# A change to a kernel

A Trainium2 kernel in raw Bass. Each change is traced through the code before it is run; then its result is given, and at the end why.

## The inputs

The reference program's inputs, by name, type and shape:

~~~text
x: float32 [3125, 256]
src: int32 [53125]
dst: int32 [53125]
L0_gnn_W: float32 [256, 256]
L0_gnn_b: float32 [256]
L0_gnn_alpha: float32 [1]
L0_mix_w_qkv: float32 [256, 768]
L0_mix_b_qkv: float32 [768]
L0_mix_kln_g: float32 [32]
L0_mix_kln_b: float32 [32]
L0_mix_vln_g: float32 [32]
L0_mix_vln_b: float32 [32]
L0_mix_w1: float32 [256, 256]
L0_mix_b1: float32 [256]
L0_mix_w2: float32 [256, 256]
L0_mix_b2: float32 [256]
L0_ffn_Wr: float32 [256, 8]
L0_ffn_br: float32 [8]
L0_ffn_W1: float32 [8, 256, 256]
L0_ffn_b1: float32 [8, 256]
L0_ffn_g1: float32 [8, 256]
L0_ffn_be1: float32 [8, 256]
L0_ffn_m1: float32 [8, 256]
L0_ffn_v1: float32 [8, 256]
L0_ffn_W2: float32 [8, 256, 256]
L0_ffn_b2: float32 [8, 256]
L0_ffn_g2: float32 [8, 256]
L0_ffn_be2: float32 [8, 256]
L0_ffn_m2: float32 [8, 256]
L0_ffn_v2: float32 [8, 256]
L0_ffn_Wo: float32 [8, 256, 256]
L0_ffn_bo: float32 [8, 256]
~~~

## The kernel

This version passes the check below. Parts that the changes do not touch are left out, as marked.

~~~python
import numpy as np
import concourse.bass as bass
from concourse import mybir
from contextlib import ExitStack
N, D, E = 3125, 256, 53125
P = 112
NT = 28
NP = P * NT
TG = 4
NG = NT // TG
GN = TG * P
LAST = N - (NT - 1) * P
EXP = 8
# ... lines 14 to 20 left out
KV_PEEL, KV_BODY, KV_LOOP = 4, 8, 2
KV_REST = KV_PEEL + KV_BODY * KV_LOOP
# ... lines 23 to 29 stand in the diff
LN_EPS, BN_EPS = 1e-5, 1e-3
O_WT, O_KV, O_W1, O_W2, O_WR, O_WQ = 0, 256, 768, 1024, 1280, 1288
# ... lines 32 to 35 left out
def build(nc, x_d, edges_d, wffn_d, bn_d, wsm_d, col_d, row_d, bo_d, out_d):
# ... lines 37 to 40 left out
    ds = bass.ds
    table_d = nc.dram_tensor("table_d", [NP, 2 * D], f16).ap()
    base_d = nc.dram_tensor("base_d", [NP, D], f32).ap()
# ... lines 44 to 49 stand in the diff
            return where.enter_context(nc.sbuf_tensor(name, shape, dt))
        def sem(name):
            return ctx.enter_context(nc.semaphore(name))
# ... lines 53 to 58 left out
        ident = sb("ident", [128, 128], f32)
# ... lines 60 to 63 left out
        wrs = sb("wrs", [128, 2, 2, EXP], f32r)
# ... lines 65 to 71 stand in the diff
        epsc = sb("epsc", [128, 1], f32)
# ... lines 73 to 78 left out
        pro = ExitStack()
# ... lines 80 to 110 left out
        fb_e = sb("fb_e", [EP, 2], i32, pro)
        fb_g = sb("fb_g", [EP, 2 * D], f16, pro)
        fb_o = sb("fb_o", [EP, P], f16, pro)
        fb_d = sb("fb_d", [EP, 1], f32, pro)
# ... lines 115 to 120 stand in the diff
        t2 = sb("t2", [128, 2, GN], f32)
        x2T = sb("x2T", [128, 2, 2, GN], f32r)
# ... lines 123 to 129 stand in the diff
        bst2 = sb("bst2", [P, 6], f32)
# ... lines 131 to 135 left out
        lg = sb("lg", [P, TG, EXP], f32)
# ... lines 137 to 144 stand in the diff
        wlo = sb("wlo", [128, EXP, 3, 2, D], f32r)
        t1 = sb("t1", [128, 2, GN], f32)
        h1 = sb("h1", [128, 2, 2, GN], f32r)
        h2 = sb("h2", [128, 2, 2, GN], f32r)
        B = [ctx.enter_context(nc.psum_tensor(f"bank{i}", [128, 512], f32)) for i in range(8)]
        TRP = [B[0], B[1]]
# ... lines 151 to 157 stand in the diff
        ML = B[7][:P, D + 2 * P:D + 2 * P + TG * EXP]
        S = {n: sem(n) for n in (
            "edges_in nxt_in x_in0 x_in1 x_in2 x_in3 wsm_in col_in row_in bn_in bo_in w_in0 w_in1 w_in2 w_in3 w_in4 w_in5 w_in6 w_in7 "
# ... lines 161 to 177 stand in the diff
        def settle(eng):
            eng.sem_inc(S["settled"], 1)
        def bc_out(ap, n):
            return ap.rearrange("p (o m) -> p o m", o=1).to_broadcast([ap.shape[0], n, ap.shape[1]])
        def bc_in(ap, m):
            return ap.rearrange("p (n o) -> p n o", o=1).to_broadcast([ap.shape[0], ap.shape[1], m])
        A_AT, X_AT, W_AT = (None, 0, 1, 2), (3, 4, 5, 6), 8
        NORM_AT = {2: 0, 3: 1, 5: 2}
        MP_BEFORE = (1, 2, 3, 4, 4, 4, 4, 4, 4)
        def alone(q):
            return isinstance(q, int) and q == 0
        def mt_of(q, t):
            return B[t % 2][:, 0:2 * P] if alone(q) else MT
        def mp_of(q, t):
# ... lines 192 to 197 stand in the diff
        def _(sp):
# ... lines 199 to 205 left out
            sp.dma_start(T["rowv"][:, :], row_d.to_broadcast([128, RW])).then_inc(S["row_in"], 16)
# ... lines 207 to 220 stand in the diff
            sp.dma_start(T["cnt_t"][:, :], cnt_d.rearrange("(t p) -> t p", p=P)).then_inc(S["cnt_in"], 16)
            ef = edges_d.rearrange("e two -> (e two)")
            sp.wait_ge(S["starts_sb"], 1)
            with sp.Fori(0, NT) as t:
                v = sp.value_load(starts[0:1, ds(t, 1)], min_val=0, max_val=E - WIN)
                sp.dma_start(win[:, ds(t, 1), :, :].rearrange("p o s two -> p o (s two)"),
                             ef[ds(v * 2, 2 * WIN)].rearrange("(p o k) -> p o k", p=128, o=1))\
                    .then_inc(S["win_in"], 16)
                sp.wait_ge(S["win_in"], (t + 1) * 16)
                settle(sp)
            def load_base(t, k):
                settle(sp)
                sp.dma_start(bs[:, k, 0, :], base_d[ds(t * P, P), :]).then_inc(S[f"bs_in{k}"], 16)
                sp.dma_start(bs[:, k, 1, :], self_d[ds(t * P, P), :]).then_inc(S[f"bs_in{k}"], 16)
            def load_xg(q):
                settle(sp)
                sp.dma_start(xg[:, :, :, :, :].rearrange("p t h c n -> p t (h c n)").bitcast(f32),
                             xnT_d[ds(q * TG, TG), :, :].rearrange("t p n -> p t n")).then_inc(S["xg_in"], 16)
            sp.sem_inc(S["out_sent"], 1)
            sp.wait_ge(S["base_out"], 64)
            sp.wait_ge(S["own_out"], 64)
            sp.wait_ge(S["fb_over"], 1)
            for k in range(XT):
                sp.wait_ge(S[f"xT_out{k}"], 16 * (NT // XT))
# ... lines 245 to 271 stand in the diff
            def link(ins):
# ... lines 273 to 279 stand in the diff
                          allow_small_or_imprecise_dtypes=True).then_inc(S["consts"], 1)
            pool.iota(tbase[:, :], [[P, NT]], base=0, channel_multiplier=0,
                      allow_small_or_imprecise_dtypes=True).then_inc(S["consts"], 1)
            pool.iota(iotaP[:, :], [[1, P]], base=0, channel_multiplier=0,
                      allow_small_or_imprecise_dtypes=True).then_inc(S["consts"], 1)
            link(pool.memset(ident[:, :], 0.0))
            pool.affine_select(out=ident[:, :], in_=ident[:, :], compare_op=ALU.not_equal, fill=1.0, base=0,
                               pattern=[[-1, 128]], channel_multiplier=1).then_inc(S["consts"], 1)
            link(pool.memset(T["ltri"][:, :], 1.0))
            pool.affine_select(out=T["ltri"][:, :], in_=T["ltri"][:, :], compare_op=ALU.is_gt, fill=0.0, base=0,
                               pattern=[[1, NT]], channel_multiplier=-1).then_inc(S["consts"], 1)
            pool.memset(T["ones"][:, :], 1.0).then_inc(S["consts"], 1)
            pool.memset(T["vsum"][:, :], 0.0).then_inc(S["consts"], 1)
            pool.memset(T["kvn"][:, :, :], 1.0).then_inc(S["consts"], 1)
# ... lines 294 to 296 left out
            pool.memset(fb_z[:, :], 0.0).then_inc(S["consts"], 1)
            pool.memset(T["kvs"][:, :, :], 0.0).then_inc(S["consts"], 1)
            pool.iota(posn[:, :], [[1, EC]], base=0, channel_multiplier=EC,
                      allow_small_or_imprecise_dtypes=True).then_inc(S["consts"], 1)
# ... lines 301 to 321 left out
                pool.tensor_copy(idx[:, k:k + 1, :], win[:, ds(t, 1), :, 0]).then_inc(S["idx_ready"], 1)
# ... lines 323 to 361 left out
            pool.sem_inc(S["fb_over"], 1)
            with pool.Fori(TG // 2, NT // 2 - 1) as i:
                tile_gathers(i * 2, 0)
                tile_gathers(i * 2 + 1, 1)
            tile_gathers(NT - 2, 0)
# ... lines 367 to 373 stand in the diff
                               bias=epsc[:P, :]).then_inc(S["ln_std"], 1)
                act.wait_ge(S["ln_ready"], i + 1)
                with act.Fori(7 * i, 7 * i + 7) as t:
                    act.activation(xn[:, ds(t, 1), :], x_all[:, ds(t, 1), :], ACT.Identity,
                                   bias=T["nmr"][:, ds(t, 1)], scale=T["rstd"][:, ds(t, 1)])\
                        .then_inc(S["xn_ready"], 1)
            act.wait_ge(S["xn_ready"], NT)
            act.wait_ge(S["bsc_ready"], 2)
# ... lines 382 to 387 stand in the diff
            act.activation(T["cnt_ab"][:, :], CNT[:CA, 0:CB], ACT.Copy).then_inc(S["cnt_sb"], 1)
            act.wait_ge(S["wkv_ready"], 2)
            act.activation(wkv[:, 0, :, :], wsm[:, :, O_KV:O_KV + 512], ACT.Copy).then_inc(S["wrest_hi"], 1)
            act.activation(T["sq"][0:33, :].bitcast(f32r), T["bkv"][:, :], ACT.Copy).then_inc(S["wrest_hi"], 1)
            act.activation(bkvs[0:32, :], T["bkv"][0:32, :], ACT.Copy).then_inc(S["wrest_hi"], 1)
            act.activation(onesr[:, :], T["one33"][:, :], ACT.Copy).then_inc(S["wrest_hi"], 1)
            act.wait_ge(S["deg_sb"], 1)
            act.activation(T["deg"][:, :], T["deg"][:, :], ACT.Sqrt).then_inc(S["deg_sqrt"], 1)
            def table_high(n, slot, used):
# ... lines 397 to 401 left out
                ins.then_inc(S["xs_hi"], 1)
# ... lines 403 to 405 left out
            def kv_copy(t, k):
                after(act, "tr_ps", t - 1)
                act.activation(T["xc"][:, k % 2:k % 2 + 1, :], xn[:, ds(t, 1), :], ACT.Copy).then_inc(S["xc_ready"], 1)
# ... lines 409 to 457 left out
            for c in range(2):
                act.activation(wms[:, 0, c, :], KVP[c][:, 0:D], ACT.Copy).then_inc(S["wm_hi"], 1)
            act.sem_inc(S["pro_over"], 1)
# ... lines 461 to 464 left out
            def weights_high(e):
                act.wait_ge(S[f"w_in{e}"], 16)
                act.activation(whi[:, e, :, :, :], wst[:, :, :, :] if e == 0 else wraw[:, e, :, :, :],
                               ACT.Copy).then_inc(S["w_hi"], 1)
            act.sem_inc(S["l1_act"], 1)
            act.sem_inc(S["l2_act"], 1)
            def expert_relu(l, g, e, after_mlp=False):
# ... lines 472 to 476 left out
                for c in range(2):
                    act.wait_ge(S[name + "_ps"], m * 2 + (c + 1))
                    act.activation(buf[:, c, :], banks[c][:, 0:GN], ACT.Relu, bias=bnbi[:, l, e, c:c + 1],
                                   scale=bnsc[:, l, e, c:c + 1]).then_inc(S[name + "_act"], 1)
# ... lines 481 to 489 stand in the diff
                for c in range(2):
                    act.wait_ge(S["g_ps"], q * 2 + (c + 1))
                    act.activation(t2[:, c, :], H2P[c][:, 0:GN], ACT.Gelu, bias=cm[:, c:c + 1]).then_inc(S["g_act"], 1)
                act.wait_ge(S["g_act"], q * 2 + 2)
                after(act, "mp_ps", q * 8 - 4)
                act.activation(gT[:, 0, :, :], t2[:, :, :], ACT.Copy).then_inc(S["g_hi"], 1)
            def agg_high(q, t):
                after(act, "mp_ps", q * 8 + t if t else q * 8 - 4)
                act.wait_ge(S["mt_ps"], (mt_count(q, A_AT[t]) if t else a0_count(q)) + 1)
                act.activation(aT[:, 0, :, :], mt_of(q, t).rearrange("p (c n) -> p c n", c=2), ACT.Copy)\
                    .then_inc(S["mt_hi"], 1)
            def x2_high(q, t):
                after(act, "l1_ps", q * 16)
                act.wait_ge(S["mt_ps"], mt_count(q, X_AT[t]) + 1)
                act.activation(x2T[:, 0, :, t * P:t * P + P], mt_of(q, t).rearrange("p (c n) -> p c n", c=2), ACT.Copy)\
                    .then_inc(S["mt_hi"], 1)
            def deviation(q, t):
                act.wait_ge(S["var_ready"], q * TG + (t + 1))
                act.activation(sd2[:, t:t + 1], mv2[:, t, 1:2], ACT.Sqrt, bias=epsc[:P, :]).then_inc(S["std_ready"], 1)
            def norm(q, t):
                act.wait_ge(S["nmr_ready"], q * TG + (t + 1))
                act.activation(xn2[:, t, :], x1[:, t, :], ACT.Identity, bias=nm2[:, t:t + 1],
                               scale=rs2[:, t:t + 1]).then_inc(S["xn2_ready"], 1)
# ... lines 513 to 518 stand in the diff
            load_weights(2)
# ... lines 520 to 539 left out
            softmax(0)
# ... lines 541 to 546 stand in the diff
                expert_relu(0, g, 1)
                expert_relu(1, g, 0, prepare)
                expert_high(0, g, 1)
                expert_high(1, g, 0)
                for e in range(1, EXP - 1):
                    if prepare and e in (1, 3, 5):
                        agg_low(q * TG + (e // 2 + 1))
                    expert_relu(0, g, e + 1)
                    if prepare and e == 6:
                        deviation(q, 3)
                    expert_relu(1, g, e)
                    if prepare and e in NORM_AT:
                        norm(q, NORM_AT[e])
                    if prepare and e == 6:
                        x2_high(q, 0)
                    expert_high(0, g, e + 1)
                    if prepare and e == 6:
                        x2_high(q, 1)
                    expert_high(1, g, e)
                    if prepare:
                        if e in (1, 2, 4):
                            deviation(q, e // 2)
                        if e in (1, 3, 5):
                            agg_high(q, e // 2 + 1)
                if prepare:
                    norm(q, 3)
                    x2_high(q, 2)
                if ahead:
                    agg_low(q * TG + TG)
                expert_relu(1, g, EXP - 1)
                if prepare:
                    x2_high(q, 3)
                expert_high(1, g, EXP - 1)
                if prepare:
# ... lines 581 to 590 stand in the diff
            def link(ins):
# ... lines 592 to 602 left out
            def row_scales(i):
# ... lines 604 to 606 left out
                dve.scalar_tensor_tensor(out=T["nmr"][:, w], in0=T["mv"][:, w, 0], scalar=-1.0, in1=T["rstd"][:, w],
                                         op0=ALU.mult, op1=ALU.mult).then_inc(S["ln_ready"], 1)
            def one_hots(c, k):
                after(dve, "one_free", c - 1)
                dve.tensor_tensor(oneA[:, k, :, :], iotaA[:, :, :],
                                  ab_f[:, 0, ds(c * CH, CH)].rearrange("p (o m) -> p o m", o=1)
                                  .to_broadcast([EP, CA, CH]), ALU.is_equal).then_inc(S["one_ready"], 1)
                dve.tensor_tensor(oneB[:, k, :, :], iotaB[:, :, :],
                                  ab_f[:, 1, ds(c * CH, CH)].rearrange("p (o m) -> p o m", o=1)
                                  .to_broadcast([EP, CB, CH]), ALU.is_equal).then_inc(S["one_ready"], 1)
# ... lines 617 to 625 left out
            link(dve.memset(viol[:, :], 0.0))
# ... lines 627 to 633 stand in the diff
            dve.tensor_tensor(viol[:, 0:EC - 1], edg[:, 0:EC - 1, 1], edg[:, 1:EC, 1], ALU.is_gt)
# ... lines 635 to 640 left out
            dve.wait_ge(S["consts"], CONSTS)
# ... lines 642 to 647 left out
            dve.tensor_scalar(T["bntmp"][:, :, :, :], bnv[:, :, 4, :, :], BN_EPS, None, ALU.add).then_inc(S["bn_v"], 1)
# ... lines 649 to 653 left out
            link(dve.tensor_tensor(bnsc[:, :, :, :], T["bntmp"][:, :, :, :], bnv[:, :, 1, :, :], ALU.mult))
            link(dve.tensor_tensor(T["bntmp"][:, :, :, :], bnv[:, :, 0, :, :], bnv[:, :, 3, :, :], ALU.subtract))
# ... lines 656 to 661 stand in the diff
                link(dve.reduce_sum(T["gm"][:, c, :], wv, axis=AX))
                link(dve.tensor_scalar(T["gm"][:, c, :], T["gm"][:, c, :], -1.0 / HC, None, ALU.mult))
                ins = dve.tensor_tensor(wv, wv, bc_in(T["gm"][:, c, :], HC), ALU.add)
# ... lines 665 to 671 left out
            dve.tensor_tensor(T["bkv"][:, :].rearrange("p (h d) -> p h d", d=HC), brow_v, bc_in(T["gb"][:, :], HC),
                              ALU.add).then_inc(S["wkv_ready"], 1)
# ... lines 674 to 851 left out
            dve.sem_inc(S["l1_lo"], 1)
            dve.sem_inc(S["l2_lo"], 1)
# ... lines 854 to 866 left out
            def agg_own(q, t, src):
                if t == 0:
                    after(dve, "mt_ps", mt_count(q - 1, A_AT[3]) + 1)
                else:
                    dve.wait_ge(S["mt_ps"], (mt_count(q, A_AT[t - 1]) if t > 1 else a0_count(q)) + 1)
                dve.wait_ge(S[f"bs_in{t % 2}"], q * 64 + (t // 2 * 32 + 32))
                dve.wait_ge(S["agg_evac"], q * TG + (t + 2))
                dve.scalar_tensor_tensor(out=ag2[:, :], in0=bs[:, t % 2, 1, :], scalar=ro[:, ds(q * TG + t, 1)],
                                         in1=src, op0=ALU.mult, op1=ALU.add).then_inc(S["ag_ready"], 1)
# ... lines 876 to 879 left out
            def agg_cut(q, t):
                dve.wait_ge(S["mt_hi"], q * 8 + (t + 1))
                dve.tensor_tensor(aT[:, 1, :, :], mt_of(q, t).rearrange("p (c n) -> p c n", c=2),
                                  aT[:, 0, :, :].bitcast(f32), ALU.subtract).then_inc(S["mt_lo"], 1)
            def x2_cut(q, t):
                w = slice(t * P, t * P + P)
                dve.wait_ge(S["mt_hi"], q * 8 + (t + 5))
                dve.tensor_tensor(x2T[:, 1, :, w], mt_of(q, t).rearrange("p (c n) -> p c n", c=2),
# ... lines 888 to 893 stand in the diff
                dve.wait_ge(S["st_ready"], q * TG + (t + 1))
                settle(dve)
                dve.bn_aggr(mv2[:, t, :], bst2[:, :]).then_inc(S["var_ready"], 1)
            def scales(q, t):
# ... lines 898 to 900 left out
                dve.scalar_tensor_tensor(out=nm2[:, t:t + 1], in0=mv2[:, t, 0:1], scalar=-1.0, in1=rs2[:, t:t + 1],
                                         op0=ALU.mult, op1=ALU.mult).then_inc(S["nmr_ready"], 1)
            def softmax(q):
# ... lines 904 to 912 left out
                dve.reduce_sum(sm[:, :], lg2[:, :, :], axis=AX).then_inc(S["r_sum"], 1)
                dve.wait_ge(S["r_sum"], q * 2 + 1)
# ... lines 915 to 942 stand in the diff
            mlp(0)
# ... lines 944 to 962 left out
            weights_low(6)
# ... lines 964 to 983 stand in the diff
                        one_hot(q * TG + TG, e - 5)
                    if prepare and e in NORM_AT:
# ... lines 986 to 1007 stand in the diff
                    agg_add(q + 1, 0)
# ... lines 1009 to 1026 stand in the diff
                pe.wait_ge(S["one_ready"], c * 2 + 2)
                for j in range(CH):
                    ins = pe.matmul(CNT[:CA, 0:CB], oneA[:, k, :, j], oneB[:, k, :, j],
                                    start=first and j == 0, stop=last and j == CH - 1, skip_group_check=True)
# ... lines 1031 to 1038 left out
            pe.sem_inc(S["cnt_ps"], 1)
            ones = T["ones"]
            pe.wait_ge(S["consts"], CONSTS)
            pe.wait_ge(S["cnt_in"], 16)
            pe.transpose(CNT[:P, 128:128 + NT], T["cnt_t"][:, :], ident[:NT, :NT]).then_inc(S["cntT_ps"], 1)
# ... lines 1044 to 1078 left out
            def kv_turn(t, k):
# ... lines 1080 to 1084 left out
                if not const or t >= 3:
                    last = const and t - 3 == NT - 1
# ... lines 1087 to 1137 left out
            ins.then_inc(S["wm_ps"], 1)
# ... lines 1139 to 1149 stand in the diff
                    pe.wait_ge(S["mt_lo"], mt_count(g, X_AT[3]) + 1)
                pe.wait_ge(S["w_lo"], e + 1)
                after(pe, "l1_act", m * 2)
                for c in range(2):
# ... lines 1154 to 1158 left out
                    ins.then_inc(S["l1_ps"], 1)
            def layer2(g, e, after_mlp=False):
# ... lines 1161 to 1164 left out
                pe.wait_ge(S["l1_hi"], m + 1)
# ... lines 1166 to 1171 left out
                for c in range(2):
                    w = slice(128 * c, 128 * c + 128)
                    for k in range(2):
                        ins = pe.matmul(H2P[c][:, 0:GN], whi[:, e, 1, k, w], h1[:, 1, k, :], start=False, stop=k == 1)
                    ins.then_inc(S["l2_ps"], 1)
            def layer3(g, e):
# ... lines 1178 to 1192 stand in the diff
                for c in range(2):
                    w = slice(128 * c, 128 * c + 128)
                    for k in range(2):
                        pe.matmul(H2P[c][:, 0:GN], wms[:, 0, k, w], xg[:, :, 0, k, :], start=k == 0, stop=False)
                        pe.matmul(H2P[c][:, 0:GN], wms[:, 0, k, w], xg[:, :, 1, k, :], start=False, stop=False)
                        ins = pe.matmul(H2P[c][:, 0:GN], wms[:, 1, k, w], xg[:, :, 0, k, :], start=False, stop=k == 1)
                    ins.then_inc(S["g_ps"], 1)
            def small_bank(mt, mp):
                after(pe, "mt_lo", mt)
                after(pe, "mp_free", mp)
# ... lines 1203 to 1223 left out
            def project(q, t):
# ... lines 1225 to 1231 left out
                for i, (lhs, at, wts) in enumerate(((gT, w, w2s), (aT, slice(0, P), wgT))):
                    if i and alone(q):
                        pe.wait_ge(S["mt_lo"], t + 1)
# ... lines 1235 to 1238 left out
                ins.then_inc(S["mp_ps"], 1)
# ... lines 1240 to 1248 left out
                ins.then_inc(S["r_ps"], 1)
# ... lines 1250 to 1260 stand in the diff
            for t in range(TG):
# ... lines 1262 to 1268 left out
            layer1(0, 0)
# ... lines 1270 to 1294 stand in the diff
                    if prepare and e in (1, 2, 4):
                        project(q, e // 2)
                    if prepare and e == 6:
                        x2_transpose(q, 0)
                    layer3(g, e - 1)
                    if prepare and e in (1, 3, 5):
                        agg_transpose(q, e // 2 + 1)
                    if prepare and e == 6:
                        x2_transpose(q, 1)
                if ahead:
                    agg(q * TG + TG, 1)
                if prepare:
                    x2_transpose(q, 2)
                layer2(g, EXP - 1)
                if prepare:
                    x2_transpose(q, 3)
                layer3(g, EXP - 2)
                if prepare:
# ... lines 1313 to 1322 stand in the diff
    a = {k: np.asarray(v) for k, v in inputs.items()}
# ... lines 1324 to 1346 left out
~~~

## The check

Each version is built for the chip and then run in the instruction-level simulator with its race detector on. The run must end, and the outputs must be finite and agree with the reference within bounds. A version can fail by a data race, a semaphore race, a deadlock, NaN or inf, wrong values, a read of memory that it has not written, or a refusal by the build. The simulator fills memory that was never written with NaN and refuses most reads of bytes that still belong to an earlier tile.

## Change 1, to the kernel above

~~~diff
--- before.py
+++ after.py
@@ -23,7 +23,7 @@
 UNIT_TURNS = (2, 6)
 XT = 4
 TB_SLOTS = 7
-CONSTS = 16
+CONSTS = 15
 WS = WIN // 128
 US = 8
 SCALE = 2048.0
@@ -44,6 +44,7 @@
     self_d = nc.dram_tensor("self_d", [NP, D], f32).ap()
     xnT_d = nc.dram_tensor("xnT_d", [NT, 128, 4 * P], f32).ap()
     cnt_d = nc.dram_tensor("cnt_d", [NP], f32).ap()
+    wt_d = nc.dram_tensor("wt_d", [3, EXP * TG, P], f32).ap()
     ctx = ExitStack()
     with ctx:
         def sb(name, shape, dt, where=ctx):
@@ -65,7 +66,7 @@
         bnsc = sb("bnsc", [128, 2, EXP, 2], f32)
         bnbi = sb("bnbi", [128, 2, EXP, 2], f32)
         cm = sb("cm", [128, 2], f32)
-        bo4 = sb("bo4", [32, TG, D], f32)
+        bos = sb("bos", [3 * EXP, D], f32r)
         rd = sb("rd", [P, NT], f32)
         ro = sb("ro", [P, NT], f32)
         br_b = sb("br_b", [P, EXP], f32)
@@ -115,6 +116,8 @@
         fb_w = sb("fb_w", [EP, 3, NT], f32, pro)
         fb_z = sb("fb_z", [EP, 512], f16, pro)
         wst = sb("wst", [128, 3, 2, D], f32, pro)
+        bo_f = sb("bo_f", [EXP, D], f32, pro)
+        bo_h = sb("bo_h", [EXP, 2, D], f32r, pro)
         pro.close()
         xg = sb("xg", [128, TG, 2, 2, P], f32r)
         bs = sb("bs", [P, 2, 2, D], f32)
@@ -123,7 +126,8 @@
         gT = sb("gT", [128, 2, 2, GN], f32r)
         x1 = sb("x1", [P, TG, D], f32)
         xb = ags
-        acc = sb("acc", [P, TG, D], f32)
+        ysb = sb("ysb", [128, 2, GN], f32)
+        wb = sb("wb", [128, 2, GN], f32)
         ag1 = sb("ag1", [P, D], f32)
         ag2 = sb("ag2", [P, D], f32)
         aT = sb("aT", [128, 2, 2, P], f32r)
@@ -137,8 +141,8 @@
         lg2 = sb("lg2", [P, TG, EXP], f32)
         mx = sb("mx", [P, TG], f32)
         sm = sb("sm", [P, TG], f32)
-        wn = sb("wn", [P, TG, EXP], f32)
-        wT = sb("wT", [TG * EXP, P], f32)
+        wn = sb("wn", [P, EXP, TG], f32)
+        wT = sb("wT", [EXP * TG, 3, P], f32)
         whi = sb("whi", [128, EXP, 3, 2, D], f32r)
         with ExitStack() as raw:
             wraw = sb("wraw", [128, EXP, 3, 2, D], f32, raw)
@@ -151,7 +155,7 @@
         KVP = [B[2], B[3]]
         KA, KS, CNT, MSC = B[4], B[5], B[6], B[7]
         H1P, H2P = [B[0], B[1]], [B[2], B[3]]
-        YP = [B[4][:P, 0:D], B[4][:P, D:2 * D], B[5][:P, 0:D], B[5][:P, D:2 * D]]
+        YP = [B[4], B[5]]
         AGG = B[6]
         MP = B[7][:P, 0:D]
         MT = B[7][:, D:D + 2 * P]
@@ -161,17 +165,18 @@
             "settled consts pool_link dve_link dve_loop_link "
             "base_mul bsc_ready ln_var ln_std ln_ready xn_ready one_ready one_free cnt_ps cnt_sb cnt_out cnt_in tot_sb cntT_ps "
             "start_ps starts_sb stf_sb flag_ps flag_sb deg_sb deg_sqrt dinv_sb base_out "
-            "xs_hi tb_ready tb_out0 tb_out1 tb_out2 tb_out3 tb_out4 tb_out5 tb_out6 own_out win_in idx_ready "
+            "xs_hi tb_ready tb_out0 tb_out1 tb_out2 tb_out3 tb_out4 tb_out5 tb_out6 own_out win_in idx_ready bo_hi bo_lo "
             "wkv_ready wrest_hi wrest_lo w_hi w_lo bn_v bn_sd bn_ready rT_ps rT_sb wm_ps wm_hi wm_lo pro_over "
             "xc_ready tr_ps xT_hi xT_lo xT_out0 xT_out1 xT_out2 xT_out3 kv_ps sq_ready s2_ready sd_ready kn_ready v_added kv_sum kvs_sb "
             "fb_zero fb_link fb_wt fb_idx fb_gath fb_oh fb_mm fb_sum fb_res fb_scaled fb_add fb_over "
             "gath0 gath1 dl_ready unit_done oh_ready agg_evac alo_ready ag_ready "
             "mt_ps mt_hi mt_lo mp_ps mp_free st_ready var_ready std_ready rs_ready nmr_ready xn2_ready "
             "g_ps g_act g_hi g_lo r_ps r_lg r_max r_sub r_exp r_sum w_ready xg_in bs_in0 bs_in1 "
-            "l1_ps l1_act l1_hi l1_lo l2_ps l2_act l2_hi l2_lo y_ps y_used out_sent"
+            "l1_ps l1_act l1_hi l1_lo l2_ps l2_act l2_mul l2_hi l2_lo "
+            "wt_hi wt_out wb_in0 wb_in1 wr_in wr_used l3_done y_evac held out_sent"
         ).split()}
         block = ctx.enter_context(nc.Block())
-        FROM_ONE = ("l1_act", "l1_lo", "l2_act", "l2_lo", "y_ps", "out_sent")
+        FROM_ONE = ("l1_act", "l1_lo", "l2_act", "l2_lo", "out_sent")
         def after(eng, name, value):
             if not isinstance(value, int) or value > 0:
                 eng.wait_ge(S[name], value + 1 if name in FROM_ONE else value)
@@ -192,6 +197,10 @@
             return B[5][:P, 0:D] if alone(q) and t % 2 else MP
         def mt_count(q, at):
             return q * 9 + (1 + at)
+        def out_count(g):
+            return (g + 1) * 8 + (0 if isinstance(g, int) and g == NG - 1 else 4)
+        def out_of(g, t):
+            return B[t][:P, 0:D] if isinstance(g, int) and g == NG - 1 else MP
         def a0_count(q):
             return 0 if alone(q) else q * 9 - 1
         @block.sync
@@ -207,14 +216,16 @@
             sp.dma_start(T["bn"][:, :, :, :, :], bn_d).then_inc(S["bn_in"], 16)
             sp.dma_start(T["col"][:, :], col_d).then_inc(S["col_in"], 16)
             sp.dma_start(wsm[:, :, :], wsm_d).then_inc(S["wsm_in"], 16)
-            sp.wait_ge(S["consts"], 1)
-            for t in range(TG):
-                sp.dma_start(bo4[EXP * t:EXP * t + EXP, t, :], bo_d).then_inc(S["bo_in"], 16)
+            sp.dma_start(bo_f[:, :], bo_d).then_inc(S["bo_in"], 16)
             sp.dma_start(wst[:, :, :, :], wffn_d[:, 0, :, :, :]).then_inc(S["w_in0"], 16)
             for i in range(4):
                 sp.wait_ge(S["xn_ready"], 7 * i + 7)
                 sp.dma_start(self_d.rearrange("(t p) d -> p t d", p=P)[:, 7 * i:7 * i + 7, :],
                              xn[:, 7 * i:7 * i + 7, :]).then_inc(S["own_out"], 16)
+            sp.wait_ge(S["bo_hi"], 1)
+            sp.wait_ge(S["bo_lo"], 1)
+            for r, part in enumerate((0, 0, 1)):
+                sp.dma_start(bos[EXP * r:EXP * r + EXP, :].bitcast(f32), bo_h[:, part, :].bitcast(f32)).then_inc(S["bo_in"], 16)
             sp.wait_ge(S["cnt_sb"], 1)
             sp.dma_start(cnt_d.rearrange("(a b) -> a b", b=CB), T["cnt_ab"][:, :]).then_inc(S["cnt_out"], 16)
             sp.wait_ge(S["cnt_out"], 16)
@@ -245,27 +256,62 @@
             load_xg(0)
             for t in range(2):
                 load_base(t, t % 2)
-            def group_loads(q, tiles):
-                for t in range(tiles):
-                    sp.wait_ge(S["mp_free"], q * 8 + (t + 1))
-                    load_base(q * TG + (t + 2), t % 2)
+            ov = out_d.rearrange("(g t p) d -> g p t d", t=TG, p=P)
+            def store(g):
+                sp.wait_ge(S["mp_free"], out_count(g) + TG)
+                settle(sp)
+                sp.dma_start(ov[ds(g, 1)].rearrange("g p t d -> p (g t) d"), xb[:, :, :]).then_inc(S["out_sent"], 16)
+            def send_weights(g, last):
+                after(sp, "l2_mul", g * EXP)
+                after(sp, "wr_used", g)
+                sp.wait_ge(S["mt_lo"], mt_count(g, W_AT - last) + 1)
+                settle(sp)
+                sp.dma_start(wt_d.rearrange("k r n -> r k n"), wT[:, :, :]).then_inc(S["wt_out"], 16)
+                sp.wait_ge(S["wt_out"], g * 16 + 16)
+            def load_weight(g, e):
+                settle(sp)
+                sp.dma_start(wb[:, e % 2, :],
+                             wt_d[0:1, TG * e:TG * e + TG, :].rearrange("k t n -> k (t n)").to_broadcast([128, GN]))\
+                    .then_inc(S[f"wb_in{e % 2}"], 16)
+            def load_rows(g):
+                rows = wt_d.rearrange("k (e t) n -> (k e) (t n)", t=TG)
+                sp.dma_start(wb[0:2 * EXP, 1, :], rows[EXP:3 * EXP, :]).then_inc(S["wr_in"], 16)
+                sp.dma_start(wb[2 * EXP:3 * EXP, 1, :], rows[EXP:2 * EXP, :]).then_inc(S["wr_in"], 16)
+            def next_base(q, t):
+                sp.wait_ge(S["mp_free"], q * 8 + (t + 1))
+                load_base(q * TG + (t + 2), t % 2)
+            def group(g, prepare, ahead):
+                q, last = g + 1, int(not prepare)
+                send_weights(g, last)
+                load_weight(g, 0)
+                load_rows(g)
+                if ahead:
+                    sp.wait_ge(S["g_ps"], g * 2 + 4)
+                    load_xg(g + 2)
+                if not isinstance(g, int) or g:
+                    store(g - 1)
+                sp.wait_ge(S["wr_used"], g + 1)
+                load_weight(g, 1)
+                for e in range(EXP - 2):
+                    if prepare and e in (1, 2, 4) and (ahead or e < 4):
+                        next_base(q, e // 2)
+                    sp.wait_ge(S["l2_mul"], g * EXP + (e + 1))
+                    load_weight(g, e + 2)
+                if ahead:
+                    next_base(q, 3)
             sp.wait_ge(S["g_ps"], 2)
             load_xg(1)
-            group_loads(0, TG)
-            ov = out_d.rearrange("(g t p) d -> g p t d", t=TG, p=P)
-            def store(g):
-                sp.wait_ge(S["y_used"], (g + 1) * (EXP * TG))
-                settle(sp)
-                sp.dma_start(ov[ds(g, 1)].rearrange("g p t d -> p (g t) d"), acc[:, :, :]).then_inc(S["out_sent"], 16)
-            with sp.Fori(0, NG - 2) as g:
-                sp.wait_ge(S["g_ps"], g * 2 + 4)
-                load_xg(g + 2)
-                group_loads(g + 1, TG)
-                store(g)
-            group_loads(NG - 1, 2)
-            store(NG - 2)
-            store(NG - 1)
-            after(sp, "out_sent", NG * 16)
+            for t in range(TG):
+                next_base(0, t)
+            group(0, True, True)
+            with sp.Fori(1, NG - 2) as g:
+                group(g, True, True)
+            group(NG - 2, True, False)
+            group(NG - 1, False, False)
+            for t in range(TG):
+                sp.wait_ge(S["mp_free"], out_count(NG - 1) + (t + 1))
+                sp.dma_start(ov[NG - 1, :, t, :], xb[:, t, :]).then_inc(S["out_sent"], 16)
+            after(sp, "out_sent", (NG - 1 + TG) * 16)
         @block.gpsimd
         def _(pool):
             n = [0]
@@ -273,7 +319,6 @@
                 n[0] += 1
                 ins.then_inc(S["pool_link"], 1)
                 pool.wait_ge(S["pool_link"], n[0])
-            pool.memset(bo4[:, :, :], 0.0).then_inc(S["consts"], 1)
             pool.memset(epsc[:, :], LN_EPS).then_inc(S["consts"], 1)
             for dst, m in ((iotaA, CA), (iotaB, CB), (iota_rep, P)):
                 pool.iota(dst[:, :, :], [[1, m], [0, dst.shape[2]]], base=0, channel_multiplier=0,
@@ -367,7 +412,7 @@
             tile_gathers(NT - 1, 1, False)
         @block.scalar
         def _(act):
-            act.wait_ge(S["consts"], 2)
+            act.wait_ge(S["consts"], 1)
             for i in range(4):
                 act.wait_ge(S["ln_var"], 7 * i + 7)
                 act.activation(T["rstd"][:, 7 * i:7 * i + 7], T["mv"][:, 7 * i:7 * i + 7, 1], ACT.Sqrt,
@@ -382,6 +427,8 @@
             with act.Fori(0, NT) as t:
                 act.activation(x_all[:, ds(t, 1), :], x_all[:, ds(t, 1), :], ACT.Identity,
                                bias=T["bbi"][:, ds(t, 1)], scale=T["bsc"][:, ds(t, 1)]).then_inc(S["base_mul"], 1)
+            act.wait_ge(S["bo_in"], 16)
+            act.activation(bo_h[:, 0, :], bo_f[:, :], ACT.Copy).then_inc(S["bo_hi"], 1)
             act.wait_ge(S["bn_v"], 1)
             act.activation(T["bntmp"][:, :, :, :], T["bntmp"][:, :, :, :], ACT.Sqrt).then_inc(S["bn_sd"], 1)
             act.wait_ge(S["cnt_ps"], 1)
@@ -481,9 +528,11 @@
             def expert_high(l, g, e):
                 name, buf, hi = (("l1", t1, h1), ("l2", t2, h2))[l]
                 m = g * EXP + e
-                after(act, name + "_act", m * 2 + 2)
                 if l:
-                    after(act, "y_ps", m * TG)
+                    after(act, "l2_mul", m + 1)
+                    after(act, "l3_done", m)
+                else:
+                    after(act, name + "_act", m * 2 + 2)
                 act.activation(hi[:, 0, :, :], buf[:, :, :], ACT.Copy).then_inc(S[name + "_hi"], 1)
             def mlp(q):
                 after(act, "l2_lo", (q - 1) * EXP)
@@ -513,6 +562,11 @@
             def softmax(q):
                 act.wait_ge(S["r_sub"], q + 1)
                 act.activation(lg2[:, :, :], lg[:, :, :], ACT.Exp).then_inc(S["r_exp"], 1)
+            def y_out(g):
+                act.wait_ge(S["l3_done"], (g + 1) * EXP)
+                if not isinstance(g, int) or g:
+                    act.wait_ge(S["mp_ps"], out_count(g - 1) + TG)
+                act.activation(ysb[:, 0, :], YP[0][:, 0:GN], ACT.Copy).then_inc(S["y_evac"], 1)
             def load_weights(e):
                 act.dma_start(wraw[:, e, :, :, :], wffn_d[:, e, :, :, :]).then_inc(S[f"w_in{e}"], 16)
             load_weights(1)
@@ -541,6 +595,8 @@
             weights_high(7)
             def group(g, prepare, ahead):
                 q = g + 1
+                if not isinstance(g, int) or g:
+                    y_out(g - 1)
                 if prepare:
                     agg_high(q, 0)
                     mlp(q)
@@ -581,10 +637,12 @@
                     expert_relu(0, q, 0)
                     expert_high(0, q, 0)
                     softmax(q)
-            with act.Fori(0, NG - 2) as g:
+            group(0, True, True)
+            with act.Fori(1, NG - 2) as g:
                 group(g, True, True)
             group(NG - 2, True, False)
             group(NG - 1, False, False)
+            y_out(NG - 1)
         @block.vector
         def _(dve):
             n = [0]
@@ -627,7 +685,7 @@
             row_stats(2)
             row_scales(1)
             row_stats(3)
-            dve.wait_ge(S["consts"], 4)
+            dve.wait_ge(S["consts"], 3)
             one_hots(0, 0)
             row_scales(2)
             one_hots(1, 1)
@@ -656,6 +714,9 @@
             link(dve.tensor_tensor(T["bntmp"][:, :, :, :], T["bntmp"][:, :, :, :], bnsc[:, :, :, :], ALU.mult))
             dve.tensor_tensor(bnbi[:, :, :, :], T["bntmp"][:, :, :, :], bnv[:, :, 2, :, :], ALU.add)\
                 .then_inc(S["bn_ready"], 1)
+            dve.wait_ge(S["bo_hi"], 1)
+            dve.tensor_tensor(bo_h[:, 1, :], bo_f[:, :], bo_h[:, 0, :].bitcast(f32), ALU.subtract)\
+                .then_inc(S["bo_lo"], 1)
             dve.wait_ge(S["wsm_in"], 16)
             for c in range(2):
                 wv = wsm[:, c, O_KV:O_KV + 512].rearrange("p (h d) -> p h d", d=HC)
@@ -888,6 +949,8 @@
                                   x2T[:, 0, :, w].bitcast(f32), ALU.subtract).then_inc(S["mt_lo"], 1)
             def residual(q, t):
                 dve.wait_ge(S["mp_ps"], q * 8 + (t + 1))
+                if t == 0:
+                    after(dve, "held", q)
                 dve.tensor_tensor(x1[:, t, :], mp_of(q, t), bs[:, t % 2, 0, :], ALU.add).then_inc(S["mp_free"], 1)
                 dve.wait_ge(S["mp_free"], q * 8 + (t + 1))
                 dve.bn_stats(bst2[:, :], x1[:, t, :]).then_inc(S["st_ready"], 1)
@@ -915,28 +978,34 @@
                 dve.reciprocal(sm[:, :], sm[:, :]).then_inc(S["r_sum"], 1)
             def router_weights(q):
                 dve.wait_ge(S["r_sum"], q * 2 + 2)
-                after(dve, "y_used", q * (EXP * TG))
-                dve.tensor_tensor(wn[:, :, :], lg2[:, :, :], bc_in(sm[:, :], EXP), ALU.mult).then_inc(S["w_ready"], 1)
+                dve.tensor_tensor(wn[:, :, :].rearrange("p e t -> p t e"), lg2[:, :, :], bc_in(sm[:, :], EXP), ALU.mult).then_inc(S["w_ready"], 1)
             def w_transposed(g, last):
                 dve.wait_ge(S["mt_ps"], mt_count(g, W_AT - last) + 1)
-                dve.tensor_copy(wT[:, :], MT[0:TG * EXP, 0:P]).then_inc(S["mt_lo"], 1)
-            def add_bias(g, t):
-                dve.wait_ge(S["mp_ps"], g * 8 + (t + 5))
-                dve.tensor_tensor(xb[:, t, :], MP, x1[:, t, :], ALU.add).then_inc(S["mp_free"], 1)
-            def add_expert(g, e):
-                for t in range(TG):
-                    i = g * (EXP * TG) + (e * TG + t)
-                    if t % 2 == 0:
-                        after(dve, "y_ps", i + 2)
-                    if e == 0:
-                        dve.wait_ge(S["mp_free"], g * 8 + (t + 5))
-                        dve.wait_ge(S["w_ready"], g + 1)
-                        after(dve, "out_sent", g * 16)
-                    else:
-                        dve.wait_ge(S["y_used"], i - 3)
-                    dve.scalar_tensor_tensor(out=acc[:, t, :], in0=YP[t], scalar=wn[:, t, e:e + 1],
-                                             in1=xb[:, t, :] if e == 0 else acc[:, t, :],
-                                             op0=ALU.mult, op1=ALU.add).then_inc(S["y_used"], 1)
+                after(dve, "wt_out", g * 16)
+                w = MT[0:EXP * TG, 0:P]
+                dve.tensor_copy(wT[:, 0, :], w)
+                dve.tensor_copy(wT[:, 1, :].bitcast(f32r), w).then_inc(S["wt_hi"], 1)
+                dve.wait_ge(S["wt_hi"], g + 1)
+                dve.tensor_tensor(wT[:, 2, :].bitcast(f32r), w, wT[:, 1, :], ALU.subtract).then_inc(S["mt_lo"], 1)
+            def y_out(g):
+                dve.wait_ge(S["l3_done"], (g + 1) * EXP)
+                if not isinstance(g, int) or g:
+                    dve.wait_ge(S["mp_ps"], out_count(g - 1) + TG)
+                dve.tensor_copy(ysb[:, 1, :], YP[1][:, 0:GN]).then_inc(S["y_evac"], 1)
+            def out_add(g, t):
+                dve.wait_ge(S["mp_ps"], out_count(g) + (t + 1))
+                if t == 0:
+                    dve.wait_ge(S["held"], g + 1)
+                dve.tensor_tensor(xb[:, t, :], out_of(g, t), xb[:, t, :], ALU.add).then_inc(S["mp_free"], 1)
+            def hold(g):
+                after(dve, "out_sent", g * 16)
+                dve.tensor_copy(xb[:, :, :], x1[:, :, :]).then_inc(S["held"], 1)
+            def weigh(g, e):
+                m = g * EXP + e
+                after(dve, "l2_act", m * 2 + 2)
+                dve.wait_ge(S[f"wb_in{e % 2}"], (g * (EXP // 2) + (e // 2 + 1)) * 16)
+                dve.tensor_tensor(t2[:, :, :], t2[:, :, :], bc_out(wb[:, e % 2, :], 2), ALU.mult)\
+                    .then_inc(S["l2_mul"], 1)
             agg_own(0, 0, ags[:, 0, :])
             agg_cut(0, 0)
             weights_low(0)
@@ -964,20 +1033,29 @@
             weights_low(7)
             def group(g, prepare, ahead):
                 q = g + 1
+                sent = not isinstance(g, int) or g > 0
+                if sent:
+                    y_out(g - 1)
                 if prepare:
                     agg_cut(q, 0)
                 w_transposed(g, int(not prepare))
+                if sent:
+                    out_add(g - 1, 0)
                 if prepare:
                     mlp(q)
-                add_bias(g, 0)
+                if sent:
+                    out_add(g - 1, 1)
                 if prepare:
                     one_hot(q * TG + 1, 1)
-                add_bias(g, 1)
                 cut_low("l1", g, 1)
+                if sent:
+                    out_add(g - 1, 2)
+                    out_add(g - 1, 3)
+                else:
+                    dve.sem_inc(S["mp_free"], TG)
+                weigh(g, 0)
                 cut_low("l2", g, 0)
                 for e in range(1, EXP - 1):
-                    if e == 1:
-                        add_bias(g, 2)
                     if prepare and e < 5:
                         one_hot(q * TG + (e + 3) // 2, (e + 1) % 2)
                     if ahead and e >= 5:
@@ -986,22 +1064,22 @@
                         scales(q, NORM_AT[e])
                     if prepare and e in (1, 3, 5):
                         agg_add(q, e // 2 + 1)
-                    if e == 1:
-                        add_bias(g, 3)
                     if prepare and e == 6:
                         residual(q, 3)
                     if prepare and e == 6:
                         x2_cut(q, 0)
                     cut_low("l1", g, e + 1)
+                    if e == 1:
+                        hold(g)
                     if prepare and e in (1, 2, 4):
                         residual(q, e // 2)
                     if prepare and e == 6:
                         scales(q, 3)
                         x2_cut(q, 1)
+                    weigh(g, e)
                     cut_low("l2", g, e)
                     if prepare and e in (1, 3, 5):
                         agg_cut(q, e // 2 + 1)
-                    add_expert(g, e - 1)
                 if prepare:
                     x2_cut(q, 2)
                 if ahead:
@@ -1009,18 +1087,20 @@
                     one_hot(q * TG + (TG + 1), 0)
                 if prepare:
                     x2_cut(q, 3)
+                weigh(g, EXP - 1)
                 cut_low("l2", g, EXP - 1)
-                add_expert(g, EXP - 2)
                 if prepare:
                     cut_low("l1", q, 0)
                     softmax(q)
-                add_expert(g, EXP - 1)
-                if prepare:
                     router_weights(q)
-            with dve.Fori(0, NG - 2) as g:
+            group(0, True, True)
+            with dve.Fori(1, NG - 2) as g:
                 group(g, True, True)
             group(NG - 2, True, False)
             group(NG - 1, False, False)
+            y_out(NG - 1)
+            for t in range(TG):
+                out_add(NG - 1, t)
         @block.tensor
         def _(pe):
             def count(c, k, first=False, last=False):
@@ -1139,11 +1219,10 @@
             pe.wait_ge(S["wm_lo"], 3)
             pe.wait_ge(S["wrest_lo"], 5)
             pe.sem_inc(S["pro_over"], 1)
-            pe.wait_ge(S["bo_in"], 16 * TG)
+            pe.wait_ge(S["bo_in"], 16 * 4)
             pe.wait_ge(S["bn_ready"], 1)
             def three(out, hi, lo, whi_, wlo_):
                 return [(whi_, hi), (whi_, lo), (wlo_, hi)]
-            pe.sem_inc(S["y_ps"], 1)
             def layer1(g, e):
                 m = g * EXP + e
                 if e == 0:
@@ -1178,15 +1257,21 @@
                 m = g * EXP + e
                 pe.wait_ge(S["l2_hi"], m + 1)
                 after(pe, "l2_lo", m + 1)
-                for t in range(TG):
-                    w = slice(t * P, t * P + P)
-                    if e and t % 2 == 0:
-                        pe.wait_ge(S["y_used"], m * TG + (t - 2))
+                for c in range(2):
+                    w, out = slice(128 * c, 128 * c + 128), YP[c][:, 0:GN]
                     for k in range(2):
-                        pe.matmul(YP[t], h2[:, 0, k, w], whi[:, e, 2, k, :], start=k == 0, stop=False)
-                        pe.matmul(YP[t], h2[:, 0, k, w], wlo[:, e, 2, k, :], start=False, stop=False)
-                        ins = pe.matmul(YP[t], h2[:, 1, k, w], whi[:, e, 2, k, :], start=False, stop=k == 1)
-                    ins.then_inc(S["y_ps"], 1)
+                        pe.matmul(out, whi[:, e, 2, k, w], h2[:, 0, k, :], start=False, stop=False)
+                        pe.matmul(out, wlo[:, e, 2, k, w], h2[:, 0, k, :], start=False, stop=False)
+                        ins = pe.matmul(out, whi[:, e, 2, k, w], h2[:, 1, k, :], start=False,
+                                        stop=e == EXP - 1 and k == 1)
+                ins.then_inc(S["l3_done"], 1)
+            def bias(g):
+                pe.wait_ge(S["wr_in"], g * 32 + 32)
+                after(pe, "y_evac", g * 2)
+                for c in range(2):
+                    ins = pe.matmul(YP[c][:, 0:GN], bos[:, 128 * c:128 * c + 128],
+                                    wb[0:3 * EXP, 1, :].bitcast(f32r), start=True, stop=False)
+                ins.then_inc(S["wr_used"], 1)
             def mlp(q):
                 pe.wait_ge(S["xg_in"], q * 16 + 16)
                 after(pe, "l2_act", (q - 1) * (2 * EXP))
@@ -1250,11 +1335,19 @@
             def w_transpose(g, last):
                 pe.wait_ge(S["w_ready"], g + 1)
                 small_bank(mt_count(g, W_AT - last), g * 8 + 4)
-                pe.transpose(MT[0:TG * EXP, 0:P], wn[:, :, :].rearrange("p t e -> p (t e)"), ident[:P, :P])\
+                pe.transpose(MT[0:EXP * TG, 0:P], wn[:, :, :].rearrange("p e t -> p (e t)"), ident[:P, :P])\
                     .then_inc(S["mt_ps"], 1)
-            def bias(g, t, last):
-                small_bank(mt_count(g, W_AT - last) + 1, g * 8 + (4 + t))
-                pe.matmul(MP, wT[:, :], bo4[:, t, :], start=True, stop=True).then_inc(S["mp_ps"], 1)
+            def out_transpose(g, t, last):
+                pe.wait_ge(S["y_evac"], g * 2 + 2)
+                if isinstance(g, int) and g == NG - 1:
+                    pe.wait_ge(S["l1_act"], NG * EXP * 2 + 1)
+                    pe.wait_ge(S["l2_act"], NG * EXP * 2 + 1)
+                else:
+                    small_bank(mt_count(g + 1, W_AT - last) + 1, out_count(g) + t)
+                for c in range(2):
+                    ins = pe.transpose(out_of(g, t)[:, 128 * c:128 * c + 128], ysb[:, c, t * P:t * P + P],
+                                       ident[:, :])
+                ins.then_inc(S["mp_ps"], 1)
             agg_transpose(0, 0)
             mlp(0)
             agg(TG, 0)
@@ -1270,25 +1363,32 @@
             route(0)
             def group(g, prepare, ahead):
                 q, last = g + 1, int(not prepare)
+                sent = not isinstance(g, int) or g > 0
                 if prepare:
                     agg_transpose(q, 0)
                     agg(q * TG + 1, 0)
                     mlp(q)
                 w_transpose(g, last)
+                if sent:
+                    out_transpose(g - 1, 0, last)
                 layer1(g, 1)
-                bias(g, 0, last)
+                if sent:
+                    out_transpose(g - 1, 1, last)
                 layer2(g, 0, prepare)
-                bias(g, 1, last)
+                if sent:
+                    out_transpose(g - 1, 2, last)
+                else:
+                    pe.sem_inc(S["mp_ps"], TG)
                 for e in range(1, EXP - 1):
                     if prepare and e < 6:
                         agg(q * TG + (e + 2) // 2, e % 2)
                     if ahead and e == 6:
                         agg(q * TG + TG, 0)
-                    if e == 1:
-                        bias(g, 2, last)
+                    if e == 1 and sent:
+                        out_transpose(g - 1, 3, last)
                     layer1(g, e + 1)
                     if e == 1:
-                        bias(g, 3, last)
+                        bias(g)
                     if prepare and e == 6:
                         project(q, 3)
                     layer2(g, e)
@@ -1313,10 +1413,13 @@
                     layer1(q, 0)
                     route(q)
                 layer3(g, EXP - 1)
-            with pe.Fori(0, NG - 2) as g:
+            group(0, True, True)
+            with pe.Fori(1, NG - 2) as g:
                 group(g, True, True)
             group(NG - 2, True, False)
             group(NG - 1, False, False)
+            for t in range(TG):
+                out_transpose(NG - 1, t, 1)
 def kernel(**inputs):
     import concourse.bacc as _bacc
     from concourse.bass_utils import run_bass_kernel_spmd as _run
~~~

### Trace

1. Hunks in order.
- CONSTS 16→15.
- New DRAM `wt_d` [3, 32, 112].
- `bo4` becomes `bos` [24, 256] f32r. `bo_f`/`bo_h` join the `pro` scope. `acc` becomes `ysb`, `wb` (3584 B each). `wn` is reordered to (e, t). `wT` becomes [32, 3, 112].
- `YP` becomes whole banks B[4], B[5].
- Semaphores: y_ps and y_used leave; bo_hi, bo_lo, l2_mul, wt_hi, wt_out, wb_in0/1, wr_in, wr_used, l3_done, y_evac, held arrive.
- SP: bias parts, weight round trip, per-group `store`, interleaved `next_base`.
- Pool: the `bo4` memset goes, so `consts` waits drop by one.
- ACT: `bo_hi`, `y_out`, a new `expert_high` gate. DVE: `weigh`, `hold`, `out_add`, `y_out`, three-part `w_transposed`. PE: transposed `layer3`, `bias`, `out_transpose`. Group 0 is peeled everywhere.

2. Constants. The removed memset was the first `consts` increment, so epsc is now 1 and iotaA, iotaB are 2 and 3. `act.wait_ge(consts, 1)` and `dve.wait_ge(consts, 3)` match, and the total is 15.

3. Bias operand. `bo_f` arrives at bo_in 16; ACT writes the high part (bo_hi), DVE the remainder (bo_lo), and SP waits for both before three copies. bo_in ends at 16 + 48 = 64 = `16 * 4`. Could SP's wait on bo_lo deadlock, as cnt_d is sent later? DVE makes bo_lo right after bn_ready, which needs ACT's bn_sd; ACT issues that before its `cnt_ps` wait. Nothing printed there needs cnt_d.

4. Do the bias product's rows agree? `bos` rows hold hi, hi, lo. `load_rows` takes rows[8:24], which is wt_d parts 1 and 2 (hi, lo), then rows[8:16], hi again. The products are hi·hi, hi·lo and lo·hi. Row k·8+e, columns (t n), follows from `wn` read as "p (e t)". K = 24 from partition 0, and out is [128, 448] f32 = 1792 B, within one bank.

5. PSUM accumulation. `bias(g)` has start=True, and every `layer3` has start=False. PE order at e=1 is layer1(g,2), bias(g), layer2(g,1), layer3(g,0), so the start precedes all eight experts. The PSUM page says first_mm clears the bank's written bits; does anything else start in B[4] or B[5] meanwhile? Only `mp_of(0, odd)` uses B[5], in the prologue. `bias(0)` waits wr_in 32, which follows SP's mt_lo wait on w_transposed(0), after DVE's residuals of q=0. Clear.

6. Counts for mp_ps and mp_free. Prologue: 4. Group 0: `sem_inc(..., TG)` gives 8; projects of q=1 give 9..12. Group 1: out_transpose(0, t) gives 13..16, with out_count(0) = 12. At g=3, out of 2 uses out_count(2) = 28, hence 29..32, then projects of q=4 give 33..36. Group 5: out of 4 gives 45..48, projects of q=6 give 49..52. Group 6: out of 5 gives 53..56. Tail: out_count(6) = 56, hence 57..60. In the loop's first trip, `y_out(g-1)` waits for out_count(-1)+4 = 8, which the sem_inc supplied.

7. Is the sem_inc early relative to outstanding increments? PE has passed w_ready 1 and DVE has waited for all four prologue values, so none is pending.

8. `ysb` and YP. ACT reads B[4] and DVE reads B[5], both after l3_done (g+1)·8. `bias(g+1)` waits y_evac (g+1)·2, both copies. Could one engine run two ahead and satisfy that alone? Its next y_out needs layer3 of g+1, behind that very wait. `ysb` is rewritten only after mp_ps shows four transposes of the previous group.

9. Weight traffic. w_transposed waits wt_out g·16 before rewriting wT. send_weights waits l2_mul g·8 and wr_used g, so wt_d's and wb's readers are finished. load_rows uses slot 1; load_weight(g,1) waits wr_used g+1. Later, load_weight(g,e+2) waits l2_mul g·8+e+1, which frees slot e%2. wb_in1 counts only weights: g=1, e=7 needs (4+4)·16 = 128, eight loads. The unsignalled `wT[:, 0, :]` copy precedes two further DVE writes; the PSUM page calls VectorE a strict FIFO, and the last write carries mt_lo.

10. SP deadlock with `next_base`. e=1: waits for residual(q,0), which DVE issues before weigh(g,1), and weight 1 is already loaded. e=2: residual(q,1) precedes weigh(g,2), whose weight was loaded at e=0. e=4: residual(q,2) precedes weigh(g,4), loaded at e=2. store(g-1) needs only out_add 0..3, before weigh(g,0). Without `ahead`, `e < 4` loads just tiles 2 and 3. No cycle.

11. Cross-engine cycle at a group's start. PE: w_transpose, out0, layer1(g,1), out1, layer2(g,0), out2, out3. DVE's out_add 2 follows cut_low l1(g,1), which needs ACT's expert_high(0,g,1), behind expert_relu(1,g,0), behind layer2(g,0), which PE issues before out2. out3 then needs out_add 2 and the agg whose one_hot came earlier. It proceeds.

12. `hold`. It copies x1 at e=1, before residual(q,0), which waits held q. It waits out_sent g·16 and stores 0..g-1 give exactly that, plus the initial one that `after` adds. Tail: 6 group stores + 4 = (NG-1+TG).

13. `t2`. relu → weigh (l2_act) → expert_high (l2_mul m+1, l3_done m) → cut_low (l2_hi). The ReLU output is scaled before a linear layer, so the weighted sum is unchanged in value.

14. Tail transposes use B[0..3] after l1_act and l2_act reach 113: 1 + 7·8·2. ident [128,128] with ysb [128,112] gives [112,128].

15. Reused space. The copies into `bos` read `bo_h`, whose `pro` bytes later tensors take, yet PE signals pro_over before its bo_in wait. Which tensor lands there? Pre-`whi` growth is 3072 + 896 = 3968 B, while bo_f+bo_h add 3072 B after `wst`. If allocation follows code order, bo_h lies relative to whi and wraw inside the span old wst held, which the raw loads spared. DVE's weights_low(0) follows agg_cut(0,0), which depends on PE work after bo_in. A different overlap of wst with `wlo[:, 0]` stays possible; the pro sizes are left out, so this is not settled here. The space total cannot be formed.

16. Weighing. No printed line yields a fault. The riskiest new access is bias reading `wb[0:24, 1]`, closed by `wr_in` g·32+32 and by load_weight(g,1) behind `wr_used`. The remaining doubt is the unseen layout of `pro`. Forecast: the version should pass.

Verdict before the run: it passes the check (chance of passing: 70 in 100).

### Result

The version passed the check. It also gave the right result on a Trainium2 chip.

## Why change 1 passed

A near version failed with a data race:

~~~text
RaceCondition: Single-core race (core 0)
WRITE(x1) without proper synchronization with prior op READ(x1) which is DVE instruction #414, but this WRITE is only synchronized with DVE instructions through #411.
Prior Instruction I-3710 : DVE TensorCopy out=[dt.float32@ags_set:[[1024, 112], [1, 1024]]] in=[dt.float32@x1_set:[[1024, 112], [1, 1024]]]  update:S[held]++1
Current Instruction I-3712 : DVE TensorTensor wait:S[mp_ps]>=9 out=[dt.float32@x1_set:[[1024, 112], [1, 256]]] in=[dt.float32@bank7_set:[[512, 112], [1, 256]], dt.float32@bs_set:[[1024, 112], [1, 256]]] op=AluOpType.add  update:S[mp_free]++1
~~~

From that version to this one:

~~~diff
--- before.py
+++ after.py
@@ -950,4 +950,6 @@
             def residual(q, t):
                 dve.wait_ge(S["mp_ps"], q * 8 + (t + 1))
+                if t == 0:
+                    after(dve, "held", q)
                 dve.tensor_tensor(x1[:, t, :], mp_of(q, t), bs[:, t % 2, 0, :], ALU.add).then_inc(S["mp_free"], 1)
                 dve.wait_ge(S["mp_free"], q * 8 + (t + 1))
~~~

The near version broke on `x1`, between two neighbouring DVE operations. At `e == 1`, `hold(g)` copies all of `x1` into `xb`. The next DVE call is `residual(q, 0)`, which overwrites the first 256 columns of `x1`. Both sit on one queue, but the check does not take queue order as ordering there. The message itself gives that rule: the write was "only synchronized with DVE instructions through #411", while the read is #414.

The near version lacked only `after(dve, "held", q)`. Its message shows the group 0 pair: I-3710, a TensorCopy of `x1` that increments `held`, then I-3712, a TensorTensor waiting only for `mp_ps` 9. That value is 1·8 + 0 + 1, so q = 1, t = 0. The PE wait says nothing about the copy's end.

In the passing version `hold(0)` raises `held` to 1 and `residual(1, 0)` waits for 1; later groups wait for `held` q after q holds. One wait at `t == 0` is enough, because the residuals of tiles 1 to 3 come later on the same engine.

The skill pages call VectorE a strict FIFO, and their measured same-engine hazard is a read after a write, not this write after a read. Whether the near version would go wrong on a chip was not run.

The trace in hindsight. Step 12 decides it: it places `hold` before `residual(q,0)` and quotes the wait on `held` q. It does not say that queue order alone would fail, and step 16 names `wb` as the riskiest access, while the near version broke on `x1`. Step 5 is too narrow: it says that only `mp_of(0, odd)` uses B[5], but the printed line `KA, KS, CNT, MSC = B[4], B[5], B[6], B[7]` names B[4] and B[5] as well, and the uses of `KA` and `KS` are left out of the print. Recounted: `mp_ps` 53 to 56 in group 6 and 57 to 60 in the tail, `wb_in1` 128, growth 3072 + 896 = 3968 B between the end of `pro` and `whi`, without the 3072 B that `bos` saves over `bo4` before `pro`.

Step 9 closes the unsignalled `wT[:, 0, :]` copy partly by FIFO, with `mt_lo` on the last write; the later `wt_hi` wait likely covers it too. Step 15 rested on the left-out `pro` layout. The pass settles that doubt for this build, as far as the check and that chip run reach.

To carry over. When a change adds a copy that reads a whole buffer just before the same VectorE queue overwrites it, check that the overwrite comes behind a wait that covers the copy, such as one on the copy's own semaphore, or behind an explicit drain. A wait on another engine's count that says nothing about the copy's end does not order the pair for this checker.
